# A change to a kernel

A Trainium2 kernel in raw Bass. Each change is traced through the code before it is run; then its result is given, and at the end why.

## The kernel

This version passes the check below. Parts that the changes do not touch are left out, as marked.

~~~python
import concourse.bass as bass
from concourse import mybir
from contextlib import ExitStack
fp32 = mybir.dt.float32
bf16 = mybir.dt.bfloat16
i32 = mybir.dt.int32
ALU = mybir.AluOpType
ACT = mybir.ActivationFunctionType
AX = mybir.AxisListType.X
PE_E = mybir.EngineType.PE
P = 128
F = 128
H = 4
FH = F // H
# ... lines 15 to 24 left out
KB = 3
# ... lines 26 to 32 left out
def gnn_kernel(nc, ins, out):
    N = ins["x"].shape[0]
    E = ins["src"].shape[0]
    NB = -(-N // P)
# ... lines 37 to 39 left out
    NG = NCH // U
    NIT = NG // R
    GE = U * P
    FULLP = E // GE
    REM = E - FULLP * GE
    NWIN = 2 * NB - 1
    BANKS = -(-NB // 4)
    ABANKS = (NWIN - 1) // 7 + 1
    NSLOT = NWIN + ABANKS - 1
# ... lines 49 to 57 stand in the diff
    tab += [nc.dram_tensor(f"tab{n}", (NN, F), fp32, kind="Internal").ap() for n in (1, 2, 3)]
    win_d = nc.dram_tensor("win_d", (1, NCH), fp32, kind="Internal").ap()
    rel_d = nc.dram_tensor("rel_d", (1, NCH * P), bf16, kind="Internal").ap()
    typ_d = nc.dram_tensor("typ_d", (1, NCH * P), bf16, kind="Internal").ap()
    ctx = ExitStack()
    with ctx:
        def sb(name, shape, dt=fp32):
            return ctx.enter_context(nc.sbuf_tensor(name, shape, dt))
        def sem(name):
            return ctx.enter_context(nc.semaphore(name))
        X = sb("X", [P, NB, F])
# ... lines 69 to 74 left out
        T1 = sb("T1", [P, NB, F])
        nx = sb("nx", [P, max(NB * F, GE * 4)])
        NX = nx[:, 0:NB * F].rearrange("p (b f) -> p b f", f=F)
        attr = nx[:, 0:GE * 4]
        T1f = T1[:, :, :].rearrange("p b f -> p (b f)")
# ... lines 80 to 121 left out
        Wu2 = sb("Wu2", [F, F])
# ... lines 123 to 133 left out
        aw = sb("aw", [P, H, 2, FH])
# ... lines 135 to 145 left out
        lng = sb("lng", [P, F])
# ... lines 147 to 186 left out
        rden = sb("rden", [P, NB, H])
# ... lines 188 to 190 left out
        mean = sb("mean", [P, NB])
        rstd = sb("rstd", [P, NB])
# ... lines 193 to 202 left out
        PS = ctx.enter_context(nc.psum_tensor("PS", [P, 4096], fp32))
        B7 = PS[:, 3584:4096]
# ... lines 205 to 244 left out
        xt_ready = sem("xt_ready")
        mm0 = sem("mm0")
        mm0_used = sem("mm0_used")
        mm2 = sem("mm2")
        mm2_used = sem("mm2_used")
        silu2 = sem("silu2")
        table_ready = [sem(f"table_ready{n}") for n in range(4)]
        norm_act = sem("norm_act")
# ... lines 253 to 258 stand in the diff
        xr_used = sem("xr_used")
        upx = sem("upx")
        upx_used = sem("upx_used")
        up1_sum = sem("up1_sum")
        var_ready = sem("var_ready")
        std_ready = sem("std_ready")
        wself_in = sem("wself_in")
        wself_ready = sem("wself_ready")
# ... lines 267 to 304 left out
        up1 = sem("up1")
        up1_act = sem("up1_act")
        up2 = sem("up2")
        post3 = sem("post3")
        out_done = sem("out_done")
        passed = sem("passed")
        g_ready = sem("g_ready")
        g_idx_ready = sem("g_idx_ready")
# ... lines 313 to 319 stand in the diff
        def row(v):
# ... lines 321 to 329 stand in the diff
            g = eng.value_load(npass_i[0:1, 1:2], min_val=0, max_val=1)
            return n, g
        @block.sync
        def _(sp):
            sp.wait_ge(padded, 1)
            if NB > 1:
                sp.dma_start(X[:, 0:NB - 1, :], ins["x"][0:(NB - 1) * P, :].rearrange("(b p) f -> p b f", p=P)).then_inc(x_in, 16)
            sp.dma_start(X[0:LASTR, NB - 1, :], ins["x"][(NB - 1) * P:N, :]).then_inc(x_in, 16)
            for dst, src in [(W0[:, 0:F], ins["W_w"]), (aw[:, :, :, :].rearrange("p h t f -> p (h t f)"), row(ins["a_w"].rearrange("h f -> (h f)"))),
                             (b0[:, 0:F], row(ins["W_b"])), (ab[:, :], row(ins["a_b"]))]:
                sp.dma_start(dst, src).then_inc(w0_in, 16)
            sp.wait_ge(padded, 3)
            for k, name in enumerate(("src", "dst", "typ")):
# ... lines 343 to 352 left out
            loads = [
# ... lines 354 to 358 left out
                (Wu2[:, :], ins["upd_W2"]), (bu2[:, :], row(ins["upd_b2"])), (lng[:, :], row(ins["ln_g"])),
# ... lines 360 to 364 left out
            assert len(loads) == W_LOADS
            for dst, src in loads:
                sp.dma_start(dst, src).then_inc(w_in, 16)
            sp.wait_ge(lists_ready, 3)
            sp.dma_start(win_d.rearrange("o (g u) -> (o g) u", u=U), cwin[0:NG, :]).then_inc(lists_out, 16)
            sp.dma_start(typ_d.rearrange("o (g j) -> (o g) j", j=GE), typ_b[0:NG, :]).then_inc(lists_out, 16)
            sp.wait_ge(lists_out, 32)
            sp.dma_start(winB[:, :], win_d.to_broadcast([P, NCH])).then_inc(lists_in, 16)
# ... lines 373 to 392 stand in the diff
                        sp.dma_start(idx[:, r * U:(r + 1) * U], srcT[:, r * U:(r + 1) * U]).then_inc(idx_in[r], 16)
                    npass, _ = passes_of(sp)
                with sp.Fori(0, npass) as ps:
                    k = L // 3
                    def row_load(turn, it, r):
                        sp.wait_ge(row_free[k], turn * R + (r + 1))
                        sp.dma_start(rowB[:, r, :], (rel_d, typ_d)[k][:, bass.ds(it * (R * GE) + r * GE, GE)].to_broadcast([P, GE])).then_inc(row_in[k][r], 16)
                    if L == 0:
# ... lines 401 to 403 left out
                        sp.sem_inc(passed, 1)
# ... lines 405 to 407 left out
                    def iteration(it, last):
                        turn = ps * NIT + it
                        for r in range(R):
                            sp.wait_ge(idx_used[L], turn * R + (r + 1))
                            sp.dma_start(idx[:, r * U:(r + 1) * U],
                                         srcT[:, bass.ds(it * (R * U) + (R + r) * U, U)]).then_inc(idx_in[r], 16)
                            if L in (0, 3):
                                if r < R - 2:
                                    row_load(turn, it, r + 2)
                                elif not last:
                                    row_load(turn + 1, it + 1, r + 2 - R)
# ... lines 419 to 430 stand in the diff
            nc.gpsimd.iota(m16_i[:, :], pattern=[[0, P // 16], [1, 16]], base=0, channel_multiplier=0).then_inc(iotas, 1)
            nc.gpsimd.iota(pcol_i[:, :], pattern=[[0, 1]], base=0, channel_multiplier=1).then_inc(iotas, 1)
            nc.gpsimd.memset(attr[:, :], 0.0).then_inc(pool_pads, 1)
            nc.gpsimd.memset(nd[:, :, :], 0.0).then_inc(pool_pads, 1)
            nc.gpsimd.memset(wr[:, :, :, :], 1.0).then_inc(pool_pads, 1)
            nc.gpsimd.memset(den[:, :, :], 0.0).then_inc(pool_pads, 1)
            nc.gpsimd.memset(ar[:, :], 1.0).then_inc(pool_pads, 1)
            nc.gpsimd.memset(zeros[:, :], 0.0).then_inc(pool_pads, 1)
            def gather(L, turn, loads):
                width = ROW0 if L == 0 else F
                for r in range(R):
                    pool.wait_ge(slot_free[L], turn * R + (r + 1))
                    pool.wait_ge(idx_in[r], loads * 16 + 16)
                    pool.sem_inc(passed, 1)
                    for u in range(U):
                        s = r * U + u
# ... lines 447 to 453 stand in the diff
                with pool.Fori(0, NB * NCH) as n:
                    pool.wait_ge(g_idx_ready, n + 1)
# ... lines 456 to 475 stand in the diff
                else:
                    with pool.Fori(0, npass * NIT) as turn:
                        gather(L, turn, pool.snap(npass * (L * NIT) + turn))
        @block.scalar
        def _(act):
            act.wait_ge(w0_tr, 1)
            nc.scalar.copy(W0T, B7[:, 0:F]).then_inc(w0_cp, 1)
            act.wait_ge(w0_tr, 2)
            nc.scalar.copy(W0[:, F:KW], B7[:, 0:2 * H]).then_inc(w0_cp, 1)
            for i in range(BANKS):
                act.wait_ge(xt_tr, i + 1)
                nc.scalar.copy(XT[:, cols(i)], PS[:, cols(i)]).then_inc(xt_ready, 1)
            def columns(i):
                return PS[:, i * 512:i * 512 + U * P].rearrange("p (u g) -> p u g", u=U)[:, :, 0:NG]
# ... lines 490 to 508 left out
                    act.wait_ge(t_ready, g + 1)
                    nc.scalar.activation(wr[:, r, :, 0:H], tt[:, r, :, :], ACT.Exp).then_inc(w_ready, 1)
                    act.wait_ge(part_dve, g * 2 + 1)
                    nc.scalar.copy(p[:, 16:32], left[:, :]).then_inc(part_act, 1)
                    act.wait_ge(part_act, g * 2 + 2)
                    nc.scalar.copy(p[:, 48:80], p[:, 0:32]).then_inc(dup_done, 1)
                    nc.scalar.copy(p[:, 80:96], p[:, 0:16]).then_inc(dup_done, 1)
            def normalise(n, dst):
                for h, (b0_, b1_) in enumerate(((0, HNB), (HNB, NB))):
# ... lines 518 to 525 stand in the diff
                o = nc.scalar.activation(T1[:, b, :], ident[:, :], ACT.Copy, scale=rc[:, b:b + 1])
            o.then_inc(rc_diag, 1)
            normalise(1, X)
            for i in range(BANKS):
                act.wait_ge(rc_bc, i + 1)
                nc.scalar.copy(rcB[:, cols(i)], PS[:, cols(i)]).then_inc(rc_cp, 1)
            act.wait_ge(part_dve, npass * (NIT * R * 2))
            act.wait_ge(dup_done, npass * (NIT * R * 2))
            act.sem_inc(passed, 1)
# ... lines 535 to 539 left out
                    act.wait_ge(attr_tr, g + 1)
                    nc.scalar.copy(arT[0:ATK, :], B7[0:ATK, 0:HALF].bitcast(bf16)).then_inc(attr_T, 1)
                    act.wait_ge(hid_mm, g + 1)
                    act.wait_ge(hid_free, g + 1)
                    nc.scalar.activation(hid[:, :, :].rearrange("p u f -> p (u f)"), B7, ACT.Silu).then_inc(hid_act, 1)
            act.wait_ge(hid_free, npass * (NIT * R) + 1)
            nc.scalar.activation(ew[:, :], ew[:, :], ACT.Sigmoid, bias=be2[:, 0:1]).then_inc(ew_ready, 1)
            normalise(2, X)
            for i in range(BANKS):
# ... lines 549 to 555 stand in the diff
            for i in range(BANKS):
                act.wait_ge(up1_sum, i + 1)
                nc.scalar.activation(T1f[:, cols(i)], T1f[:, cols(i)], ACT.Silu).then_inc(up1_act, 1)
            normalise(3, T1)
            normalise(4, X)
            normalise(5, X)
        @block.vector
        def _(dve):
            done = [0]
# ... lines 565 to 569 left out
            def loose(instr):
                done[0] += 1
                instr.then_inc(dve_order, 1)
                return done[0]
            def settle():
                dve.wait_ge(dve_order, done[0])
            for L in range(2):
                dve.sem_inc(row_free[L], R)
            dve.sem_inc(bank7_free, 1)
            dve.sem_inc(vals_ready[1], 1)
            dve.sem_inc(hid_free, 1)
            V.memset(X[:, NB - 1, :], 0.0).then_inc(padded, 1)
# ... lines 582 to 600 left out
            loose(V.scalar_tensor_tensor(pmod[:, :], ptmp[:, :], -float(NREL), pcol[:, :], ALU.mult, ALU.add))
            settle()
            dve.sem_inc(consts, 1)
            dve.wait_ge(w0_in, 16 * W0_LOADS)
            for half in range(2):
                v = aw[:, :, 1 - half, :]
                loose(V.tensor_tensor(hv[:, half, :].rearrange("p (h f) -> p h f", h=H), ident[:, :].rearrange("p (h f) -> p h f", h=H), v, ALU.mult))
                loose(V.tensor_tensor(hv[:, 2 + half, :].rearrange("p (h f) -> p h f", h=H), b0[:, 0:F].rearrange("p (h f) -> p h f", h=H), v, ALU.mult))
            settle()
# ... lines 610 to 623 left out
            tmp = T1f[0:NG, 0:GE]
            link(V.scalar_tensor_tensor(tmp, edge_f[0:NG, 1, :], 0.5 * PAD_DST, edge_f[0:NG, 1, :], ALU.is_lt, ALU.mult))
            link(V.tensor_reduce(cmax[0:NG, :], tmp.rearrange("p (u j) -> p u j", u=U), AX, ALU.max))
            link(V.scalar_tensor_tensor(cspan[0:NG, :], cwin[0:NG, :], -float(HALF), cmax[0:NG, :], ALU.mult, ALU.add))
            link(V.tensor_scalar(cspan[0:NG, :], cspan[0:NG, :], float(P), None, ALU.is_ge))
            link(V.tensor_reduce(viol[0:NG, :], cspan[0:NG, :], AX, ALU.max))
            def copy_xt(L):
                for i in range(BANKS):
                    dve.wait_ge(xt_tr, BANKS * L + i + 1)
                    V.tensor_copy(XT[:, cols(i)], PS[:, cols(i)]).then_inc(xt_ready, 1)
            for i in range(KGROUPS):
                if i == KGROUPS - 2:
# ... lines 636 to 640 left out
                b = range(KB * i, min(KB * (i + 1), NB))
                q = PS[:, i % 7 * 512:i % 7 * 512 + KW * len(b)].rearrange("p (b k) -> p b k", k=KW)
                s = slice(b[0], b[-1] + 1)
                loose(V.tensor_tensor(T0[:, s, :], q[:, :, 0:ROW0], b0[:, 0:ROW0].unsqueeze(1).to_broadcast([P, len(b), ROW0]), ALU.add))
                V.tensor_tensor(sd[:, s, :], q[:, :, ROW0:KW], b0[:, ROW0:KW].unsqueeze(1).to_broadcast([P, len(b), H]), ALU.add).then_inc(mm0_used, 1)
            dve.wait_ge(mm0_used, KGROUPS)
# ... lines 647 to 649 left out
            link(V.tensor_scalar(ext[:, H:2 * H], ext[:, H:2 * H], -1.0, None, ALU.mult))
            dve.sem_inc(ext_ready, 1)
            dve.wait_ge(ext_tr, 1)
            link(V.tensor_reduce(exc[:, :], B7[0:2 * H, 0:P], AX, ALU.max))
            V.tensor_scalar(exq[:, :], ident[0:2 * H, 0:2 * H], exc[:, 0:1], None, ALU.mult).then_inc(ext_diag, 1)
# ... lines 655 to 661 left out
            link(V.tensor_tensor(isfast[:, :], bad[:, :], rng1[:, :], ALU.mult))
            link(V.tensor_scalar(gen[:, :], isfast[:, :], -1.0, 1.0, ALU.mult, ALU.add))
            loose(V.tensor_scalar(npass_f[:, 0:1], gen[:, :], float(NB - 1), 1.0, ALU.mult, ALU.add))
            loose(V.tensor_copy(npass_f[:, 1:2], gen[:, :]))
            loose(V.tensor_scalar(pstep[:, :], gen[:, :], 2.0, None, ALU.mult))
            link(V.tensor_copy(mx[:, :, :], exB[:, 0:H].unsqueeze(1).to_broadcast([P, NB, H])))
            V.tensor_copy(npass_i[:, :], npass_f[:, :]).then_inc(npass_ready, 1)
            def places(ps):
                V.tensor_scalar(cwinc[0:NG, :], cwin[0:NG, :], isfast[0:NG, 0:1], pb[0:NG, 0:1], ALU.mult, ALU.add).then_inc(place_step, 1)
                dve.wait_ge(place_step, ps * 2 + 1)
                r3 = T1f[0:NG, 0:GE].rearrange("p (u j) -> p u j", u=U)
                V.scalar_tensor_tensor(r3, cwinc[0:NG, :].unsqueeze(2).to_broadcast([NG, U, P]), -float(HALF),
                                       edge_f[0:NG, 1, :].rearrange("p (u j) -> p u j", u=U), ALU.mult, ALU.add).then_inc(place_step, 1)
                dve.wait_ge(place_step, ps * 2 + 2)
                V.tensor_scalar(relc[0:NG, :], T1f[0:NG, 0:GE], -1.0, float(P), ALU.max, ALU.min).then_inc(relc_ready, 1)
# ... lines 677 to 679 left out
            with dve.If(general == 1):
# ... lines 681 to 684 left out
                with dve.Fori(0, NB) as w:
                    with dve.Fori(0, NCH) as c:
# ... lines 687 to 690 left out
                        V.tensor_scalar(g_ohm[:, :], g_oh[:, :], BIG, -BIG, ALU.mult, ALU.add).then_inc(g_ready, 1)
                        dve.wait_ge(g_got, n * 16 + 16)
                        for h in range(H):
                            V.tensor_scalar(g_dg[:, h, :], ident[:, :], g_row[:, F + h:F + h + 1], None, ALU.mult).then_inc(g_ready, 1)
# ... lines 695 to 701 left out
            def leaky(dst, src):
                link(V.scalar_tensor_tensor(dst, src, SLOPE, src, ALU.mult, ALU.max))
# ... lines 704 to 706 left out
            dve.sem_inc(node_ready, 1)
            link(V.tensor_tensor(zz[:, :, :], sd[:, :, :], ss, ALU.add))
            leaky(wself[:, :, :], zz[:, :, :])
            V.tensor_tensor(wself[:, :, :], wself[:, :, :], nodeE[:, :, H:2 * H], ALU.subtract).then_inc(wself_in, 1)
# ... lines 711 to 726 left out
            settle()
            link(V.tensor_copy(nd3[:, :, 0, :], nd[:, :, :]))
            link(V.tensor_tensor(ndr[:, :, :], nd[:, :, :], nd3[:, :, 0, :], ALU.subtract))
            link(V.tensor_copy(nd3[:, :, 1, :], ndr[:, :, :]))
            link(V.tensor_tensor(nd3[:, :, 2, :], ndr[:, :, :], nd3[:, :, 1, :], ALU.subtract))
            dve.sem_inc(nd_ready, 1)
            dve.wait_ge(lists_in, 16)
            def set_pass(L, ps):
                base = ps * PASS_STEPS
                chain = pass_set[L]
                V.tensor_scalar(winc[:, :], winB[:, :], isfast[:, 0:1], pb[:, 0:1], ALU.mult, ALU.add).then_inc(chain, 1)
                dve.wait_ge(chain, base + 1)
                V.scalar_tensor_tensor(relT[:, :], winc[:, :], -float(HALF), dstT[:, :], ALU.mult, ALU.add).then_inc(chain, 1)
# ... lines 740 to 742 left out
                V.tensor_scalar(slot_i[:, :], win_i[:, :], 37.0, None, ALU.mult).then_inc(chain, 1)
# ... lines 744 to 748 left out
                dve.sem_inc(passed, 1)
            def one_hot(L, it, r, weighted=False):
                for u in range(U):
                    c = it * (R * U) + (r * U + u)
                    o = V.tensor_scalar(oh[:, r * U + u, :], iota[:, :], relT[:, bass.ds(c, 1)],
                                        ew[:, bass.ds(c, 1)] if weighted else None,
                                        ALU.is_equal, *([ALU.mult] if weighted else []))
                o.then_inc(oh_ready[L], 1)
            with dve.Fori(0, npass) as ps:
                dve.wait_ge(slot_free[0], ps * (NIT * R) + R)
                set_pass(0, ps)
                def masks(it, r):
# ... lines 761 to 766 left out
                    dve.sem_inc(row_free[0], 1)
                def iteration(it, last):
                    turn = ps * NIT + it
                    for r in range(R):
                        g = turn * R + r
                        dve.wait_ge(got[0][r], turn * (16 * U) + 16 * U)
                        dve.sem_inc(idx_used[0], 1)
# ... lines 774 to 780 left out
                        V.scalar_tensor_tensor(lz[:, r, :, :], z[:, r, :, :], SLOPE, z[:, r, :, :], ALU.mult, ALU.max).then_inc(lz_done, 1)
                        dve.wait_ge(lz_done, g + 1)
                        V.tensor_tensor(lz[:, r, :, :], lz[:, r, :, :], dn[:, r, :, H:2 * H], ALU.subtract).then_inc(t_sub, 1)
# ... lines 784 to 788 left out
                        V.tensor_tensor(left[:, :], e, p[:, 0:16], ALU.subtract).then_inc(part_dve, 1)
                        if r + 1 < R:
                            masks(it, r + 1)
                        elif not last:
# ... lines 793 to 795 left out
                        V.tensor_tensor(v, v, wr[:, r, :, 0:H].unsqueeze(3).to_broadcast([P, U, H, FH]), ALU.mult).then_inc(vals_ready[0], 1)
                        dve.wait_ge(part_act, g * 2 + 2)
                        dve.wait_ge(part_dve, g * 2 + 1)
                        V.tensor_tensor(p[:, 32:48], left[:, :], p[:, 16:32], ALU.subtract).then_inc(part_dve, 1)
# ... lines 800 to 807 left out
            def read_sums(L, op, other):
                if ABANKS > 1:
                    hi = PS[:, 0:512 * ABANKS].rearrange("p (k n) -> p k n", n=512)
                    link(V.tensor_copy(shared[:, 1:ABANKS, :], hi[:, 1:ABANKS, 0:SHARED]))
                    link(V.tensor_tensor(hi[:, 0:ABANKS - 1, STRIDE:512], hi[:, 0:ABANKS - 1, STRIDE:512], shared[:, 1:ABANKS, :], ALU.add))
                for k in range(ABANKS):
                    n0 = STRIDE * k + (SHARED if k else 0)
                    n1 = min(STRIDE * k + 512, NN)
                    c = PS[:, n0 + SHARED * k:n1 + SHARED * k]
# ... lines 817 to 829 left out
            settle()
            for k in range(ABANKS):
                a0 = 7 * k + 1 - k % 2
                n = len(range(a0, min(7 * k + 7, NWIN), 2))
                if n:
                    b0_ = a0 // 2
                    f = sdn[:, a0 + k:a0 + k + 2 * n - 1:2, :]
                    lo, hi = den[0:HALF, b0_ + 1:b0_ + 1 + n, :], den[HALF:P, b0_:b0_ + n, :]
                    loose(V.tensor_tensor(lo, lo, f[0:HALF], ALU.add))
                    loose(V.tensor_tensor(hi, hi, f[HALF:P], ALU.add))
            settle()
            link(V.tensor_tensor(rden[:, :, :], den[:, :, 0:H], wself[:, :, :], ALU.add))
            link(V.reciprocal(rden[:, :, :], rden[:, :, :]))
            link(V.tensor_scalar(rc[:, :], den[:, :, H], 1.0, None, ALU.max))
            loose(V.tensor_scalar(cnt[:, :], den[:, :, H], 1.0, None, ALU.min))
            link(V.reciprocal(rc[:, :], rc[:, :]))
            dve.sem_inc(cnt_ready, 1)
            def psum4(i):
                return PS[:, cols(i)].rearrange("p (b f) -> p b f", f=F)
            norms = [0]
            def pipeline(banks, steps):
                marks = {}
                for t in range(banks[0], banks[-1] + len(steps)):
# ... lines 853 to 863 stand in the diff
                return m
            def normalise(dst, *steps):
                norms[0] += 1
# ... lines 867 to 873 stand in the diff
                    loose(V.tensor_tensor(mb[:, s], st[:, s, 2], st[:, s, 5], ALU.add))
                    settle()
                    loose(V.tensor_scalar(mean[:, s], mean[:, s], 0.5, None, ALU.mult))
# ... lines 877 to 899 stand in the diff
            for k, n in enumerate((48, 80, 96)):
                loose(V.tensor_scalar(psel[:, k:k + 1], pcol[:, :], float(n), None, ALU.is_lt))
            settle()
            link(V.tensor_tensor(psel[:, 2:3], psel[:, 2:3], psel[:, 1:2], ALU.subtract))
            link(V.tensor_tensor(psel[:, 1:2], psel[:, 1:2], psel[:, 0:1], ALU.subtract))
            for k in range(3):
                loose(V.scalar_tensor_tensor(psel[:, k:k + 1], pcol[:, :], float(ATT + k), psel[:, k:k + 1], ALU.is_equal, ALU.add))
            def two_parts(src, p1, p2):
                link(V.tensor_copy(p1, src))
                link(V.tensor_tensor(src, src, p1, ALU.subtract))
                link(V.tensor_copy(p2, src))
                link(V.tensor_tensor(src, src, p2, ALU.subtract))
# ... lines 912 to 914 left out
            link(V.tensor_scalar(We1b[:, :], ohT[:, 0, :], psel[:, 0:1], None, ALU.mult))
            link(V.scalar_tensor_tensor(We1b[:, :], ohT[:, 1, :], psel[:, 1:2], We1b[:, :], ALU.mult, ALU.add))
            link(V.scalar_tensor_tensor(We1b[:, :], We1, psel[:, 2:3], We1b[:, :], ALU.mult, ALU.add))
# ... lines 918 to 922 left out
            dve.sem_inc(parts_ready, 1)
# ... lines 924 to 935 left out
            with dve.Fori(0, npass) as ps:
# ... lines 937 to 941 left out
                def iteration1(it, last):
                    for r in range(R):
# ... lines 944 to 946 left out
                        elif not last:
                            masks1(it + 1, 0)
                        dve.wait_ge(hid_act, g + 1)
                        V.tensor_tensor(hid[:, :, :], hid[:, :, :], We2[:, :].unsqueeze(1).to_broadcast([P, U, F]), ALU.mult).then_inc(prod_done, 1)
                        dve.wait_ge(prod_done, g + 1)
                        V.tensor_reduce(ew[:, bass.ds(it * (R * U) + r * U, U)], hid[:, :, :], AX, ALU.add).then_inc(hid_free, 1)
                masks1(0, 0)
                with dve.Fori(0, NIT - 1) as it:
                    iteration1(it, False)
                iteration1(NIT - 1, True)
            dve.wait_ge(slot_free[1], npass * (NIT * R) + R)
            read_sums(1, ALU.add, XT)
# ... lines 959 to 965 stand in the diff
                s = slice(b[0], b[-1] + 1)
                dve.wait_ge(mm2, i + 1)
                V.tensor_tensor(NX[:, s, :], psum4(i), bagg[:, :].unsqueeze(1).to_broadcast([P, len(b), F]), ALU.add).then_inc(mm2_used, 1)
            for i in range(BANKS):
                dve.wait_ge(silu2, i + 1)
                dve.wait_ge(xr, i + 1)
                V.tensor_tensor(NX[:, nodes(i), :], psum4(i), bu2[:, :].unsqueeze(1).to_broadcast([P, len(blocks(i)), F]), ALU.add).then_inc(xr_used, 1)
            dve.wait_ge(xr_used, BANKS)
            loose(V.tensor_tensor(X[:, :, :], X[:, :, :], lnb[:, :].unsqueeze(1).to_broadcast([P, NB, F]), ALU.add))
            dve.wait_ge(ew_ready, 1)
            reset_pass()
# ... lines 977 to 996 stand in the diff
            def self_part(i):
                dve.wait_ge(xr, BANKS + i + 1)
                V.tensor_tensor(NX[:, nodes(i), :], psum4(i), bias3[:, nodes(i), :], ALU.add).then_inc(xr_used, 1)
            for i in range(BANKS):
                self_part(i)
            dve.wait_ge(xr_used, 2 * BANKS)
            loose(V.tensor_tensor(NX[:, :, :], NX[:, :, :], X[:, :, :], ALU.add))
            reset_pass()
            with dve.Fori(0, npass) as ps:
                dve.wait_ge(slot_free[3], ps * (NIT * R) + R)
                set_pass(3, ps)
                def masks3(it, r):
# ... lines 1009 to 1014 left out
                    dve.sem_inc(row_free[1], 1)
                def iteration3(it, last):
                    turn = ps * NIT + it
                    for r in range(R):
                        if r + 1 < R:
                            masks3(it, r + 1)
                        elif not last:
                            masks3(it + 1, 0)
                        dve.wait_ge(got[3][r], turn * (16 * U) + 16 * U)
                        dve.sem_inc(idx_used[3], 1)
                        dve.wait_ge(rel_ready, turn * R + (r + 1))
                        v = vals[:, r * U:(r + 1) * U, 0:F]
                        V.tensor_tensor(v, v, B7.rearrange("p (u f) -> p u f", u=U), ALU.add).then_inc(vals_ready[1], 1)
                masks3(0, 0)
                with dve.Fori(0, NIT - 1) as it:
                    iteration3(it, False)
                iteration3(NIT - 1, True)
            dve.wait_ge(slot_free[3], npass * (NIT * R) + R)
            read_sums(3, ALU.mult, rcB)
# ... lines 1034 to 1040 stand in the diff
            for L in range(4):
                pe.sem_inc(slot_free[L], R)
            pe.wait_ge(consts, 1)
# ... lines 1044 to 1053 stand in the diff
            def dense(dst_sem, ready, terms):
                for i in range(BANKS):
                    for s, before, ahead, most in ready:
                        pe.wait_ge(s, before + min(i + 1 + ahead, most))
                    for b in blocks(i):
                        for k, (lhs, rhs) in enumerate(terms):
                            o = T.matmul(PS[:, b * P:(b + 1) * P], lhs[:, b * P:(b + 1) * P], rhs,
                                         start=k == 0, stop=k == len(terms) - 1)
                    o.then_inc(dst_sem, 1)
            def zero_banks(n=7):
                for i in range(n):
                    T.matmul(PS[:, i * 512:(i + 1) * 512], zeros[0:1, 0:P], zeros[0:1, :], start=True, stop=False, skip_group_check=True)
            pe.wait_ge(w0_in, 16 * W0_LOADS)
            T.transpose(B7[:, 0:F], W0[:, 0:F], ident[:, :]).then_inc(w0_tr, 1)
            pe.wait_ge(w0_cp, 1)
            pe.wait_ge(heads_ready, 1)
            T.matmul(B7[:, 0:2 * H], W0T, A[:, :], start=True, stop=True).then_inc(w0_tr, 1)
            pe.wait_ge(x_in, 16 * (1 + (NB > 1)))
            x_transposed(0)
            def list_columns(k, bank):
                for u in range(U):
                    o = T.transpose(PS[:, bank * 512 + u * P:bank * 512 + u * P + NG], edge_f[0:NG, k, u * P:(u + 1) * P], ident[0:NG, 0:NG])
# ... lines 1076 to 1079 left out
            for i in range(KGROUPS):
                b = range(KB * i, min(KB * (i + 1), NB))
                pe.wait_ge(xt_ready, max(b[-1] // 4, min(i, BANKS - 1)) + 1)
                if i >= 7:
                    pe.wait_ge(mm0_used, i - 6)
                for k, n in enumerate(b):
                    o = T.matmul(PS[:, i % 7 * 512 + k * KW:i % 7 * 512 + (k + 1) * KW], XT[:, n * P:(n + 1) * P], W0[:, :], start=True, stop=True)
# ... lines 1087 to 1091 left out
            T.transpose(B7[0:2 * H, 0:P], ext[:, :], ident[:, :]).then_inc(ext_tr, 1)
            pe.wait_ge(ext_diag, 1)
            T.matmul(B7[:, 0:2 * H], ones[0:2 * H, :], exq[:, :], start=True, stop=True)
            T.matmul(B7[:, 2 * H:2 * H + 1], ones[:, :], viol[:, :], start=True, stop=True).then_inc(ext_bc, 1)
            pe.wait_ge(mm0_used, KGROUPS)
            pe.wait_ge(attr_in, 16 * (1 + (REM > 0)))
            av = attr[:, :].rearrange("p (u j k) -> p u k j", u=U, k=4)
            for k in range(4):
                for u in range(U):
                    o = T.transpose(PS[:, k * 512 + u * P:k * 512 + u * P + NG], av[0:NG, u, k, :], ident[0:NG, 0:NG])
# ... lines 1102 to 1104 left out
            T.transpose(B7[:, 0:P], Wmr[:, :], ident[:, :])
            T.transpose(B7[:, P:2 * P], Wsr[:, :], ident[:, :]).then_inc(wt_tr, 1)
            pe.wait_ge(wt_used, 1)
            npass, general = passes_of(pe)
            with pe.If(general == 1):
                with pe.Fori(0, NB) as w, pe.Fori(0, NCH) as c:
                    n = pe.snap(w * NCH + c)
                    pe.wait_ge(g_ready, n * 8 + w + 8)
                    T.matmul(B7, g_oh[:, :], g_dg[:, :, :].rearrange("p h e -> p (h e)"), start=True, stop=False)
                    T.matmul(B7, g_ohm[:, :], ident4[:, :, :].rearrange("p h e -> p (h e)"), start=False, stop=True).then_inc(g_mm, 1)
            pe.wait_ge(node_ready, 1)
            T.matmul(B7[:, 0:NB * 2 * H], swap[:, :], nodeE[:, :, :].rearrange("p b k -> p (b k)"), start=True, stop=True).then_inc(node_sw, 1)
# ... lines 1117 to 1127 left out
            def scatter(r, u, w):
                s = r * U + u
                return T.matmul(PS[:, bass.ds(w * HALF, P)], vals[:, s, 0:F], oh[:, s, :],
                                start=False, stop=False, skip_group_check=True)
            with pe.Fori(0, npass) as ps:
                pe.wait_ge(pass_set[0], ps * PASS_STEPS + PASS_STEPS)
                pe.sem_inc(passed, 1)
                def fetch(it, r, wins):
# ... lines 1136 to 1138 left out
                    for u in range(U):
                        o = T.matmul(B7[:, NDP0 + u * NDP:NDP0 + (u + 1) * NDP], ohT[:, r % R, u * P:(u + 1) * P],
                                     ndf[:, bass.ds(wins[u] * NDP, NDP)], start=False, stop=False, skip_group_check=True)
                    o.then_inc(sd_ready, 1)
                def iteration(it, last):
                    wins = slots(it, 0 if last else 1)
                    for r in range(R):
# ... lines 1146 to 1154 left out
                        for u in range(U):
                            o = T.matmul(DENP[:, bass.ds(wins[r][u] * DW, DW)], oh[:, r * U + u, :], wr[:, r, u, :],
# ... lines 1157 to 1164 left out
            T.matmul(B7[:, 0:NSLOT * DW], swap[:, :], D[:, :, :].rearrange("p w k -> p (w k)"), start=True, stop=True).then_inc(den_sw, 1)
            for i in range(BANKS):
                pe.wait_ge(acc_read, min(i + 2, ABANKS))
                for b in blocks(i):
                    o = T.transpose(PS[:, b * P:(b + 1) * P], AG[:, b * P:(b + 1) * P], ident[:, :])
# ... lines 1170 to 1172 left out
            for u in range(U):
                T.matmul(B7[:, u * F:(u + 1) * F], S[:, u, :], eW1[:, :], start=True, stop=False)
                o = T.matmul(B7[:, u * F:(u + 1) * F], S1[:, :], eb1[:, :], start=False, stop=True)
            o.then_inc(we1_mm, 1)
            pe.wait_ge(rc_diag, 1)
            pe.wait_ge(xt_ready, BANKS * 2)
            for i in range(BANKS):
                for b in blocks(i):
                    o = T.matmul(PS[:, b * P:(b + 1) * P], ones[:, :], T1[:, b, :], start=True, stop=True)
                o.then_inc(rc_bc, 1)
            pe.wait_ge(rc_cp, BANKS)
            zero_banks()
            pe.wait_ge(parts_ready, 1)
            with pe.Fori(0, npass) as ps:
                pe.wait_ge(pass_set[1], ps * PASS_STEPS + PASS_STEPS)
                pe.sem_inc(passed, 1)
                with pe.Fori(0, NIT) as it:
                    turn = pe.snap(ps * NIT + it)
                    wins = slots(it)
                    for r in range(R):
                        g = turn * R + r
                        pe.wait_ge(attr_cp, g + 1)
                        T.transpose(B7[:, 0:HALF].bitcast(bf16), ar[:, :], identb[:, :]).then_inc(attr_tr, 1)
                        pe.wait_ge(oh_ready[1], g + 1)
                        pe.wait_ge(got[1][r], turn * (16 * U) + 16 * U)
                        pe.sem_inc(idx_used[1], 1)
                        scatter(r, 0, wins[r][0])
                        pe.wait_ge(attr_T, g + 1)
                        T.matmul(B7, arT[0:ATK, :], We1b[0:ATK, :], start=True, stop=True).then_inc(hid_mm, 1)
# ... lines 1202 to 1204 left out
            dense(post1, [(acc_read, ABANKS, 1, ABANKS)], [(AG, W1[:, :])])
            x_transposed(2)
            dense(mm2, [(xt_ready, BANKS * 2, 0, BANKS)], [(XT, Wagg[:, :])])
            dense(xr, [(mm2_used, 0, 0, BANKS)], [(XT, Wres[:, :])])
            for i in range(BANKS):
                pe.wait_ge(xr_used, i + 1)
                T.matmul(PS[:, cols(i)], Wu1[:, 0, :], XT[:, cols(i)], start=True, stop=True).then_inc(upx, 1)
            pe.wait_ge(upx_used, BANKS)
            zero_banks()
            with pe.Fori(0, npass) as ps:
                pe.wait_ge(pass_set[2], ps * PASS_STEPS + PASS_STEPS)
                pe.sem_inc(passed, 1)
                with pe.Fori(0, NIT) as it:
                    turn = pe.snap(ps * NIT + it)
                    wins = slots(it)
                    for r in range(R):
                        pe.wait_ge(oh_ready[2], turn * R + (r + 1))
                        pe.wait_ge(got[2][r], turn * (16 * U) + 16 * U)
                        pe.sem_inc(idx_used[2], 1)
# ... lines 1224 to 1233 stand in the diff
            zero_banks()
            pe.wait_ge(ew_ready, 1)
            pe.sem_inc(passed, 1)
            with pe.Fori(0, npass) as ps:
                pe.wait_ge(pass_set[3], ps * PASS_STEPS + PASS_STEPS)
                pe.sem_inc(passed, 1)
                def relations(turn, r):
                    pe.wait_ge(ohT_ready[1], turn * R + (r + 1))
                    pe.wait_ge(vals_ready[1], turn * R + (r + 1))
                    for u in range(U):
                        for k in range(2):
                            o = T.matmul(B7[:, u * F:(u + 1) * F], ohT[:, r % R, u * P:(u + 1) * P], relb[:, k, :], start=k == 0, stop=k == 1)
# ... lines 1246 to 1262 left out
            dense(post3, [(acc_read, ABANKS * 3, 1, ABANKS)], [(AG, WmT[:, :])])
_INS = {'x': 'x', 'src': 'src', 'dst': 'dst', 'attr': 'edge_attr_4', 'typ': 'edge_type_64',
# ... lines 1265 to 1285 left out
~~~

## The check

Each version is built for the chip and then run in the instruction-level simulator with its race detector on. The run must end, and the outputs must be finite and agree with the reference within bounds. A version can fail by a data race, a semaphore race, a deadlock, NaN or inf, wrong values, a read of memory that it has not written, or a refusal by the build. The simulator fills memory that was never written with NaN and refuses most reads of bytes that still belong to an earlier tile.

## Change 1, to the kernel above

~~~diff
--- before.py
+++ after.py
@@ -49,9 +49,15 @@
     assert BANKS <= 7 and ABANKS <= 7 and NG <= P and NWIN * 37 < 7 * 256 + 37 and NB > 1
     HBANK = (BANKS + 1) // 2
     HNB = min(4 * HBANK, NB)
+    QBANK = HBANK // 2
+    QNB = 4 * QBANK
     KGROUPS = -(-NB // KB)
     def blocks(i):
         return range(4 * i, min(4 * i + 4, NB))
+    def nodes(i):
+        return slice(blocks(i)[0], blocks(i)[-1] + 1)
+    def piece_of(i):
+        return 0 if i < QBANK else 1 if i < HBANK else 2
     def cols(i):
         return slice(blocks(i)[0] * P, (blocks(i)[-1] + 1) * P)
     tab = [nc.dram_tensor("tab0", (NN, ROW0), fp32, kind="Internal").ap()]
@@ -253,6 +259,9 @@
         norm_dve = sem("norm_dve")
         scale_ready = sem("scale_ready")
         wk_ready = sem("wk_ready")
+        div_done = sem("div_done")
+        x_added = sem("x_added")
+        g_done = sem("g_done")
         cnt_ready = sem("cnt_ready")
         bias3_step = sem("bias3_step")
         xr = sem("xr")
@@ -313,7 +322,9 @@
         g_got = sem("g_got")
         g_mm = sem("g_mm")
         block = ctx.enter_context(nc.Block())
-        ACT_REST = (NB - HNB) // 2
+        ACT1 = range(0, HNB - 3)
+        ACT2 = range(NB - (NB - HNB) // 2, NB)
+        assert QNB <= ACT1[-1]
         PASS_STEPS = 7
         W_LOADS = 21
         W0_LOADS = 4
@@ -321,9 +332,11 @@
             return v.rearrange("(o f) -> o f", o=1).to_broadcast([P, v.shape[0]])
         def col(v):
             return v.rearrange("(f o) -> f o", o=1)
-        def norm_wait(eng, n):
-            eng.wait_ge(norm_act, 2 * n)
-            eng.wait_ge(norm_dve, n)
+        def norm_wait(eng, n, piece=2):
+            eng.wait_ge(norm_act, 3 * n - 2 + piece)
+            if piece:
+                eng.wait_ge(norm_dve, 2 * n - 2 + piece)
+        PIECES = [(0, QNB), (QNB, HNB), (HNB, NB)]
         def passes_of(eng):
             eng.wait_ge(npass_ready, 1)
             n = eng.value_load(npass_i[0:1, 0:1], min_val=1, max_val=NB)
@@ -373,20 +386,14 @@
             for L in range(4):
                 rows = {0: T0[:, :, :], 1: X[:, :, :], 2: T1[:, :, :], 3: X[:, :, :]}[L]
                 t = tab[L].rearrange("(b p) f -> p b f", p=P)
-                if L == 0:
-                    sp.wait_ge(mm0_used, -(-HNB // KB))
-                elif L == 2:
-                    sp.wait_ge(silu2, HBANK)
-                else:
-                    sp.wait_ge(norm_act, 2 * (L if L == 1 else 4) - 1)
-                sp.dma_start(t[:, 0:HNB, :], rows[:, 0:HNB, :]).then_inc(table_ready[L], 16)
-                if L == 2:
-                    sp.wait_ge(silu2, BANKS)
-                elif L:
-                    norm_wait(sp, L if L == 1 else 4)
-                else:
-                    sp.wait_ge(mm0_used, KGROUPS)
-                sp.dma_start(t[:, HNB:NB, :], rows[:, HNB:NB, :]).then_inc(table_ready[L], 16)
+                for piece, (b0_, b1_) in enumerate(PIECES):
+                    if L == 0:
+                        sp.wait_ge(mm0_used, -(-b1_ // KB))
+                    elif L == 2:
+                        sp.wait_ge(silu2, -(-b1_ // 4))
+                    else:
+                        norm_wait(sp, L if L == 1 else 4, piece)
+                    sp.dma_start(t[:, b0_:b1_, :], rows[:, b0_:b1_, :]).then_inc(table_ready[L], 16)
                 if L == 0:
                     sp.wait_ge(edge_tr_used, 1)
                     for r in range(R):
@@ -419,12 +426,12 @@
                     with sp.Fori(0, NIT - 1) as it:
                         iteration(it, False)
                     iteration(NIT - 1, True)
-            sp.wait_ge(norm_act, 2 * 5 - 1)
-            sp.dma_start(out[0:HNB * P, :].rearrange("(b p) f -> p b f", p=P), X[:, 0:HNB, :]).then_inc(out_done, 16)
-            norm_wait(sp, 5)
-            sp.dma_start(out[HNB * P:(NB - 1) * P, :].rearrange("(b p) f -> p b f", p=P), X[:, HNB:NB - 1, :]).then_inc(out_done, 16)
+            for piece, (b0_, b1_) in enumerate(PIECES):
+                norm_wait(sp, 5, piece)
+                b1_ = min(b1_, NB - 1)
+                sp.dma_start(out[b0_ * P:b1_ * P, :].rearrange("(b p) f -> p b f", p=P), X[:, b0_:b1_, :]).then_inc(out_done, 16)
             sp.dma_start(out[(NB - 1) * P:N, :], X[0:LASTR, NB - 1, :]).then_inc(out_done, 16)
-            sp.wait_ge(out_done, 16 * 3)
+            sp.wait_ge(out_done, 16 * 4)
         @block.gpsimd
         def _(pool):
             nc.gpsimd.iota(iota_i[:, :], pattern=[[1, P]], base=0, channel_multiplier=0).then_inc(iotas, 1)
@@ -447,7 +454,7 @@
                         nc.gpsimd.indirect_dma_start(
                             vals[:, s, 0:width], None, tab[L],
                             bass.IndirectOffsetOnAxis(ap=idx[:, s:s + 1], axis=0)).then_inc(got[L][r], 16)
-            pool.wait_ge(table_ready[0], 32)
+            pool.wait_ge(table_ready[0], 16 * len(PIECES))
             gather(0, 0, 0)
             npass, general = passes_of(pool)
             with pool.If(general == 1):
@@ -456,20 +463,29 @@
                     pool.sem_inc(passed, 1)
                     nc.gpsimd.indirect_dma_start(g_row[:, :], None, tab[0],
                                                  bass.IndirectOffsetOnAxis(ap=g_idx[:, 0:1], axis=0)).then_inc(g_got, 16)
+            G = nc.gpsimd
             for L in range(4):
                 if L == 1:
-                    G = nc.gpsimd
                     pool.wait_ge(wself_ready, 1)
                     G.tensor_tensor(NX.rearrange("p b (h f) -> p b h f", h=H), T0[:, :, 0:F].rearrange("p b (h f) -> p b h f", h=H),
                                     wself[:, :, :].unsqueeze(3).to_broadcast([P, NB, H, FH]), ALU.mult).then_inc(wk_ready, 1)
                     pool.wait_ge(wk_ready, 1)
+                    for i in range(BANKS):
+                        pool.wait_ge(div_done, i + 1)
+                        G.tensor_tensor(NX[:, nodes(i), :], NX[:, nodes(i), :], X[:, nodes(i), :], ALU.add).then_inc(x_added, 1)
+                if L == 2:
                     pool.wait_ge(cnt_ready, 1)
                     G.tensor_tensor(bias3[:, :, :], cnt[:, :].unsqueeze(2).to_broadcast([P, NB, F]),
                                     bmsg[:, :].unsqueeze(1).to_broadcast([P, NB, F]), ALU.mult).then_inc(bias3_step, 1)
                     pool.wait_ge(bias3_step, 1)
                     G.tensor_tensor(bias3[:, :, :], bias3[:, :, :],
                                     bself[:, :].unsqueeze(1).to_broadcast([P, NB, F]), ALU.add).then_inc(bias3_step, 1)
-                pool.wait_ge(table_ready[L], 32)
+                if L == 3:
+                    for i in range(BANKS):
+                        norm_wait(pool, 3, piece_of(i))
+                        G.tensor_tensor(T1[:, nodes(i), :], T1[:, nodes(i), :],
+                                        lng[:, :].unsqueeze(1).to_broadcast([P, len(blocks(i)), F]), ALU.mult).then_inc(g_done, 1)
+                pool.wait_ge(table_ready[L], 16 * len(PIECES))
                 if L == 0:
                     with pool.Fori(1, npass * NIT) as turn:
                         gather(0, turn, turn)
@@ -518,8 +534,10 @@
                     act.wait_ge(var_ready, 2 * n - 1 + h)
                     nc.scalar.activation(rstd[:, b0_:b1_], mb[:, b0_:b1_], ACT.Sqrt).then_inc(std_ready, 1)
                     act.wait_ge(scale_ready, 2 * n - 1 + h)
-                    for b in range(b0_ if h == 0 else NB - ACT_REST, b1_):
+                    for b in (ACT1, ACT2)[h]:
                         o = nc.scalar.activation(dst[:, b, :], NX[:, b, :], ACT.Identity, bias=shift[:, b:b + 1], scale=rstd[:, b:b + 1])
+                        if b == QNB - 1:
+                            o.then_inc(norm_act, 1)
                     o.then_inc(norm_act, 1)
             act.wait_ge(cnt_ready, 1)
             for b in range(NB):
@@ -549,7 +567,7 @@
                 act.wait_ge(mm2_used, i + 1)
                 b = blocks(i)
                 nc.scalar.activation(T1[:, b[0]:b[-1] + 1, :], NX[:, b[0]:b[-1] + 1, :], ACT.Silu).then_inc(silu2, 1)
-            act.wait_ge(table_ready[2], 32)
+            act.wait_ge(table_ready[2], 16 * len(PIECES))
             for i in range(BANKS):
                 act.wait_ge(upx, i + 1)
                 nc.scalar.activation(T1f[:, cols(i)], PS[:, cols(i)], ACT.Identity, bias=bu1[:, 0:1]).then_inc(upx_used, 1)
@@ -853,11 +871,9 @@
                     for k in reversed(range(len(steps))):
                         i = t - k
                         if banks[0] <= i <= banks[-1]:
-                            if k:
+                            if k and marks[i, k - 1]:
                                 dve.wait_ge(dve_order, marks[i, k - 1])
                             marks[i, k] = steps[k](i)
-            def nodes(i):
-                return slice(blocks(i)[0], blocks(i)[-1] + 1)
             def stats(i):
                 for b in blocks(i):
                     m = loose(V.bn_stats(st[:, b, :], NX[:, b, :]))
@@ -867,7 +883,7 @@
                 n = norms[0]
                 for h, banks in enumerate((range(HBANK), range(HBANK, BANKS))):
                     s = slice(HNB * h, (HNB, NB)[h])
-                    pipeline(banks, steps + (stats,))
+                    pipeline(banks, steps)
                     settle()
                     loose(V.tensor_tensor(ma[:, s], st[:, s, 1], st[:, s, 4], ALU.subtract))
                     loose(V.tensor_tensor(mean[:, s], st[:, s, 1], st[:, s, 4], ALU.add))
@@ -877,23 +893,31 @@
                     link(V.tensor_tensor(ma[:, s], ma[:, s], ma[:, s], ALU.mult))
                     link(V.scalar_tensor_tensor(mb[:, s], ma[:, s], 0.25 * F, mb[:, s], ALU.mult, ALU.add))
                     V.tensor_scalar(mb[:, s], mb[:, s], 1.0 / F, LN_EPS, ALU.mult, ALU.add).then_inc(var_ready, 1)
+                    if h:
+                        for b in range(ACT1[-1] + 1, HNB):
+                            o = V.tensor_scalar(dst[:, b, :], NX[:, b, :], mean[:, b:b + 1], rstd[:, b:b + 1], ALU.subtract, ALU.mult)
+                        o.then_inc(norm_dve, 1)
                     dve.wait_ge(std_ready, 2 * n - 1 + h)
                     link(V.reciprocal(rstd[:, s], rstd[:, s]))
                     V.scalar_tensor_tensor(shift[:, s], mean[:, s], -1.0, rstd[:, s], ALU.mult, ALU.mult).then_inc(scale_ready, 1)
-                for b in range(HNB, NB - ACT_REST):
-                    loose(V.tensor_scalar(dst[:, b, :], NX[:, b, :], mean[:, b:b + 1], rstd[:, b:b + 1], ALU.subtract, ALU.mult))
-                settle()
-                dve.sem_inc(norm_dve, 1)
+                for b in range(HNB, ACT2[0]):
+                    o = V.tensor_scalar(dst[:, b, :], NX[:, b, :], mean[:, b:b + 1], rstd[:, b:b + 1], ALU.subtract, ALU.mult)
+                o.then_inc(norm_dve, 1)
             def add_own(i):
                 dve.wait_ge(back, i + 1)
                 return loose(V.tensor_tensor(NX[:, nodes(i), :], psum4(i), NX[:, nodes(i), :], ALU.add))
             def divide(i):
                 h4 = NX[:, nodes(i), :].rearrange("p b (h f) -> p b h f", h=H)
-                return loose(V.tensor_tensor(h4, h4, rden[:, nodes(i), :].unsqueeze(3).to_broadcast([P, len(blocks(i)), H, FH]), ALU.mult))
-            def add_x(i):
-                return loose(V.tensor_tensor(NX[:, nodes(i), :], NX[:, nodes(i), :], X[:, nodes(i), :], ALU.add))
+                V.tensor_tensor(h4, h4, rden[:, nodes(i), :].unsqueeze(3).to_broadcast([P, len(blocks(i)), H, FH]), ALU.mult).then_inc(div_done, 1)
+            def pause(i):
+                pass
+            def stats_after(sem_):
+                def step(i):
+                    dve.wait_ge(sem_, i + 1)
+                    return stats(i)
+                return step
             dve.wait_ge(wk_ready, 1)
-            normalise(X, add_own, divide, add_x)
+            normalise(X, add_own, divide, pause, stats_after(x_added))
             copy_xt(1)
             for u in range(U):
                 V.tensor_scalar(S[:, u, 0:ATT], m16[:, 0:ATT], -4.0 * u, pcol[0:4, 0:1], ALU.add, ALU.is_equal).then_inc(sel_ready, 1)
@@ -959,7 +983,7 @@
             def relu_add(i):
                 dve.wait_ge(post1, i + 1)
                 return loose(V.scalar_tensor_tensor(NX[:, nodes(i), :], psum4(i), 0.0, X[:, nodes(i), :], ALU.max, ALU.add))
-            normalise(X, relu_add)
+            normalise(X, relu_add, stats)
             copy_xt(2)
             for i in range(BANKS):
                 b = blocks(i)
@@ -977,20 +1001,22 @@
             plain_loop(2)
             dve.wait_ge(slot_free[2], npass * (NIT * R) + R)
             read_sums(2, ALU.mult, rcB)
-            for i in range(BANKS):
+            def hidden_sum(i):
                 dve.wait_ge(up1, i + 1)
                 V.tensor_tensor(T1f[:, cols(i)], PS[:, cols(i)], T1f[:, cols(i)], ALU.add).then_inc(up1_sum, 1)
+            def hidden_ahead(i):
+                if i + 2 < BANKS:
+                    hidden_sum(i + 2)
             def add_update(i):
                 dve.wait_ge(up2, i + 1)
                 return loose(V.tensor_tensor(NX[:, nodes(i), :], psum4(i), NX[:, nodes(i), :], ALU.add))
-            normalise(T1, add_update)
-            def times_g(i):
-                dve.wait_ge(norm_act, 2 * 3 - 1 + i // HBANK)
-                return loose(V.tensor_tensor(T1[:, nodes(i), :], T1[:, nodes(i), :],
-                                             lng[:, :].unsqueeze(1).to_broadcast([P, len(blocks(i)), F]), ALU.mult))
+            for i in range(2):
+                hidden_sum(i)
+            normalise(T1, hidden_ahead, add_update, stats)
             def add_xb(i):
+                dve.wait_ge(g_done, i + 1)
                 return loose(V.tensor_tensor(NX[:, nodes(i), :], T1[:, nodes(i), :], X[:, nodes(i), :], ALU.add))
-            normalise(X, times_g, add_xb)
+            normalise(X, add_xb, stats)
             copy_xt(3)
             dve.wait_ge(bias3_step, 2)
             norm_wait(dve, 4)
@@ -1034,7 +1060,7 @@
             def add_message(i):
                 dve.wait_ge(post3, i + 1)
                 return loose(V.tensor_tensor(NX[:, nodes(i), :], psum4(i), NX[:, nodes(i), :], ALU.add))
-            normalise(X, add_message)
+            normalise(X, add_message, stats)
         @block.tensor
         def _(pe):
             T = nc.tensor
@@ -1044,10 +1070,8 @@
             def x_transposed(L):
                 n = {0: 0, 1: 1, 2: 2, 3: 4}[L]
                 for i in range(BANKS):
-                    if n and i == 0:
-                        pe.wait_ge(norm_act, 2 * n - 1)
-                    if n and i == HBANK:
-                        norm_wait(pe, n)
+                    if n and i in (0, QBANK, HBANK):
+                        norm_wait(pe, n, piece_of(i))
                     for b in blocks(i):
                         o = T.transpose(PS[:, b * P:(b + 1) * P], X[:, b, :], ident[:, :])
                     o.then_inc(xt_tr, 1)
@@ -1224,10 +1248,18 @@
                         for u in range(U):
                             o = scatter(r, u, wins[r][u])
                         o.then_inc(slot_free[2], 1)
-            for i in range(BANKS):
+            def hidden(i):
                 pe.wait_ge(acc_read, ABANKS * 2 + min(i + 2, ABANKS))
                 T.matmul(PS[:, cols(i)], Wu1[:, 1, :], AG[:, cols(i)], start=True, stop=True).then_inc(up1, 1)
-            dense(up2, [(up1_act, 0, 0, BANKS)], [(T1f, Wu2[:, :])])
+            for i in range(2):
+                hidden(i)
+            for i in range(BANKS):
+                if i + 2 < BANKS:
+                    hidden(i + 2)
+                pe.wait_ge(up1_act, i + 1)
+                for b in blocks(i):
+                    o = T.matmul(PS[:, b * P:(b + 1) * P], T1f[:, b * P:(b + 1) * P], Wu2[:, :], start=True, stop=True)
+                o.then_inc(up2, 1)
             x_transposed(3)
             dense(xr, [(xt_ready, BANKS * 3, 0, BANKS)], [(XT, WsT[:, :])])
             pe.wait_ge(xr_used, 2 * BANKS)
~~~

### Trace

1. Hunks in order.
 - Constants: QBANK, QNB, `nodes`, `piece_of`.
 - Semaphores `div_done`, `x_added`, `g_done`.
 - ACT1/ACT2 split; `norm_wait` has three pieces.
 - SP: table and output stores in three pieces, four output DMAs.
 - Pool: table waits at 48; X added to NX on Pool; bias3 moved to L==2; lng multiply of T1 on Pool at L==3.
 - ACT: ACT1/ACT2 loops, extra `norm_act`; `table_ready[2]` at 48.
 - DVE: `pipeline` accepts None marks; `normalise` takes its own stats step; DVE normalises three blocks of half 0 during h=1; hidden sums are interleaved with normalise 3.
 - PE: transposes wait per piece; `hidden` runs two banks ahead of up2.

2. Do the counts of `norm_act` and `norm_dve` match? Let NB=16: BANKS=4, HBANK=2, HNB=8, QBANK=1, QNB=4, ACT1=0..4, ACT2=12..15. ACT adds one at b=3, one at b=4 and one at b=15. The assert `QNB <= ACT1[-1]` is 4<=4, so b=3 is not the last of ACT1. DVE adds one after blocks 5..7 and one after 8..11. For n=1 the pieces wait for act 1; act 2 with dve 1; act 3 with dve 2. For n=5 they are 13; 14 with 9; 15 with 10. Each piece's blocks are covered: 0..3 are ACT only, 4..7 are ACT plus DVE. For BANKS=5, HNB=12, ACT1=0..8, QNB=4: also right.

3. An increment on only the last block covers the others because ACT and VectorE are strict FIFO, as the Trainium skill's TensorE page states; `one_hot` marks only its last instruction in the same manner. DVE's three blocks read mean and rstd of half 0. mean was settled and rstd passed through `link(V.reciprocal(...))` before scale_ready in h=0. ACT's sqrt at h=1 writes the other half of rstd. No overlap.

4. SP: L=0 waits on mm0_used at ceil(b1/3), the same group arithmetic that copied T0. L=2 waits silu2 at b1/4 rounded up, ending at BANKS. Three stores give 48, and every printed reader waits for `16 * len(PIECES)`. The output has three block stores plus the last partial block: 64, matching `16 * 4`.

5. Normalise 1. Pool writes NX, waits wk_ready, then waits div_done i+1. DVE `add_own` waits wk_ready and back; `divide` waits the mark of add_own and increments div_done; its mark is None, and `pause` gives None. Stats at k=3 wait x_added i+1. For bank 0, stats come at t=3, after divide(0) at t=1. Can Pool be stuck on divide? DVE issues all divides of the first half before or alongside its stats: with HBANK=2, divide(1) is at t=2 and stats(0) at t=3, so no cycle. Half 1 starts once ACT supplies std_ready; ACT is already in normalise(1). The X writes come after scale_ready, hence after x_added for that half. Pool's X read is ordered behind x_in through PE, back and DVE.

6. bias3 now is written at L==2, before gather 2. DVE waits `bias3_step, 2` only after normalise 4, so the value arrives before its use. Whether the bias3 bytes are shared with another buffer is in left-out lines. Every operand stays in SBUF, so GpSimd may read it.

7. Normalise 3, PE side. hidden(0), hidden(1), then hidden(2), up2(0), hidden(3), up2(1). up2(i) overwrites bank i after up1_act i+1, which follows up1_sum i+1, so the DVE read of that bank is finished. hidden(i) writes under the same acc_read threshold as before.

8. Normalise 3, DVE against ACT: can the interleave make a cycle? ACT runs all BANKS SiLUs, each waiting `up1_sum, i + 1`, before `normalise(3, T1)`. DVE in h=0 must pass `dve.wait_ge(std_ready, 2 * n - 1 + h)` before h=1. Sums issued by then are two plus those of i=0..HBANK-1, that is min(HBANK+2, BANKS). BANKS=4: sums 0,1 then 2,3, all four. BANKS=5: HBANK=3, sums 0,1 then 2,3,4, all five. BANKS=6: HBANK=3, only five; ACT would wait for the sixth and DVE for std_ready, a deadlock. BANKS=7: six of seven, the same.

9. Which size holds? `N = ins["x"].shape[0]` is not given. The assert admits up to seven banks. `max(NB * F, GE * 4)` allows NB*F on either side of GE*4; if U is 4 (B7 holds U*F columns), GE*4 is 2048, NB=16. The new assert is tight at HNB=8. At least HBANK=2 is needed, for otherwise QBANK=0 and the first increment is absent. The size remains open between 3..5 banks (safe) and 6..7 (hang).

10. T1 in normalise 3: ACT writes blocks of half 0 after scale_ready, so after up2 and the add of that half; for 4 or 5 banks all SiLUs are finished. PE reads of T1f for half 1 touch other columns. DVE h=1 stats follow up2 of half 1, before its T1 writes there.

11. Normalise 4. Pool waits norm_wait(3, piece_of(i)) before multiplying T1 of bank i; DVE waits g_done i+1, then writes NX bank i. Could ACT still read that NX bank for normalise 3? Piece 0 means blocks below QNB are done, piece 1 adds ACT's other blocks of half 0 and DVE's three, piece 2 the rest, so no. DVE rewrites mean of half 0 only after g_done HBANK, which carries norm_dve 5, the end of its reads. lng comes in the same SP load set as the lnb that DVE added to X long before, so the load is ordered by that chain.

12. PE transposes of piece 0 begin while DVE is still in half 1. They write the banks below QBANK, whose sums were already read, whereas DVE reads banks of HBANK and up. `copy_xt` follows normalise on DVE and waits xt_tr for all banks, so NX rewrites at mm2 come after every normalise read. The separate banks also avoid the collision the Trainium skill's PSUM page warns of.

13. Weighing: the riskiest access is the SiLU loop that must receive all hidden sums before std_ready; `hidden_sum(i + 2)` over the first half closes it up to five banks. Beyond five it would hang on every schedule. The size is unprinted, but the tight assert and the buffer maximum lean to about 16 to 20 blocks. No race or count fault appears. The forecast is a pass, with a hang as the main alternative.

Verdict before the run: it passes the check (chance of passing: 70 in 100).

### Result

The version deadlocked.

~~~text
DeadlockException: Deadlock detected!
simulate(): machine quiescent with 51 timeline(s) still parked — deadlock:
  core 0 I-1584: parked on SemWait { wait: SyncWait { sync_type: semaphore, id: 161, ant_name: Some("up1_sum"), wait_mode: sem_ge_imm, wait_value: Some(7), wait_reg: None }, receive_overhead_ns: 8 }
  core 0 I-3429: parked on SemWait { wait: SyncWait { sync_type: semaphore, id: 163, ant_name: Some("std_ready"), wait_mode: sem_ge_imm, wait_value: Some(5), wait_reg: None }, receive_overhead_ns: 7 }
[cut]
~~~

## Trying a fix

Step 8 found this fault. ACT's `up1_sum` wait for 7 fixes BANKS at 7, so HBANK is 4; six sums precede DVE's `std_ready` wait for 5. The lead must be BANKS - HBANK; changing it on DVE suffices. The other printed normalise calls have no such slip.

~~~diff
--- before.py
+++ after.py
@@ -1006,10 +1006,10 @@
                 V.tensor_tensor(T1f[:, cols(i)], PS[:, cols(i)], T1f[:, cols(i)], ALU.add).then_inc(up1_sum, 1)
             def hidden_ahead(i):
-                if i + 2 < BANKS:
-                    hidden_sum(i + 2)
+                if i + BANKS - HBANK < BANKS:
+                    hidden_sum(i + BANKS - HBANK)
             def add_update(i):
                 dve.wait_ge(up2, i + 1)
                 return loose(V.tensor_tensor(NX[:, nodes(i), :], psum4(i), NX[:, nodes(i), :], ALU.add))
-            for i in range(2):
+            for i in range(BANKS - HBANK):
                 hidden_sum(i)
             normalise(T1, hidden_ahead, add_update, stats)
~~~

With a lead of three, sums 0 to 2 come first and 3 to 6 during half 0, so ACT finishes its SiLUs and reaches `std_ready`. PE can keep its lead of two: `hidden(6)` precedes its wait for `up1_act` 5 and needs only `up2(3)`, hence sums 0 to 3. Every sum is still issued once and in order. The remaining risk is a fault in normalise 4 or 5, which the failing run never reached. Chance of passing: 85 in 100.

The patched version passed the check.

The pass, not repeated on a chip, confirms that the hang is gone and that nothing behind it fails. The patch cures the fault and keeps the interleaving, but a fourth sum, where there were three, now precedes `add_update(0)`. By the last bank of half 0 the lead must be at least `BANKS - HBANK`, not exactly that: by the code, issuing every sum before normalise 3 would also serve, though it was not run with PE's new order. The `acc_read` wait of `hidden(6)` adds nothing to the forecast: `hidden(5)`, issued before `up2(3)`, waits for the same count. Half 1 of normalise 3 was unreached too.

## Why change 1 failed

Two in-order streams deadlock when each waits for an increment that the other issues only after its own wait. The rule comes from the code's waits and increments. In the earlier kernel, `for i in range(BANKS):` issued every sum before `normalise(T1, add_update)`. The same semaphore cycle would hang a chip on every schedule; this was not run there.

The trace in hindsight. Step 9 rightly left the size open. Step 13 then assumed the hang away: "lean to about 16 to 20 blocks" rested on a guess about `max(NB * F, GE * 4)`, which allows either side to be larger, and on the tightness of an assert at HNB = 8, which bounds the size only from below. The verdict carried this into a pass.

The printed code pointed the other way. PE has `if i >= 7:` before `pe.wait_ge(mm0_used, i - 6)`, and banks are taken as `i % 7`. Both matter only when KGROUPS is above 7, so NB at least 22 and BANKS at least 6, where step 8 finds the hang. The `NWIN * 37 < 7 * 256 + 37` assert allows NB up to 25, which is seven banks. Before the run this was strong evidence for the size, though not proof.

Step 10's safety of T1 was likewise argued only for 4 or 5 banks; the patched version's pass bears it out at seven. Step 2's counts also hold for NB = 25, with ACT's increments after blocks 7, 12 and 24.

To carry over. When a producer loop is moved inside a half-by-half pipeline, count the items issued before the first half's cross-engine wait against all that the other engine consumes first, at every size the asserts admit. Let branches such as `if i >= 7` inform the size before setting a found hang aside.
